# A change to a kernel

A Trainium2 kernel in raw Bass. Each change is traced through the code before it is run; then its result is given, and at the end why.

## The inputs

From the reference program:

~~~python
kernel_name = 'mk_flamingo_gated_d4_seqx_r8_8317c4'
~~~

The reference program's inputs, by name, type and shape:

~~~text
x: float32 [4, 256, 128]
ctx_1024: float32 [4, 256, 128]
mask_1x1xSxS2_ik1: int32 [1, 1, 256, 256]
g_xattn: float32 [4]
g_ffn: float32 [4]
L0_xattn_wq: float32 [128, 128]
L0_xattn_wk: float32 [128, 128]
L0_xattn_wv: float32 [128, 128]
L0_xattn_wo: float32 [128, 128]
L0_ffn_classifier_weight: float32 [40, 128]
L0_ffn_e_score_correction_bias: float32 [40]
L0_ffn_gate_up_proj: float32 [40, 128, 128]
L0_ffn_down_proj: float32 [32, 128, 64]
L1_xattn_Wq: float32 [128, 128]
L1_xattn_bq: float32 [128]
L1_xattn_Wk: float32 [128, 128]
L1_xattn_bk: float32 [128]
L1_xattn_Wv: float32 [128, 128]
L1_xattn_bv: float32 [128]
L1_xattn_Wo: float32 [128, 128]
L1_xattn_bo: float32 [128]
L1_ffn_gate_w: float32 [16, 128]
L1_ffn_w_gate_up: float32 [16, 128, 128]
L1_ffn_w_down: float32 [16, 64, 128]
L1_ffn_shared_w_gate: float32 [352, 128]
L1_ffn_shared_w_up: float32 [352, 128]
L1_ffn_shared_w_down: float32 [128, 352]
L1_ffn_shared_gate_w: float32 [1, 128]
L2_xattn_w_q: float32 [128, 128]
L2_xattn_w_kv: float32 [128, 16]
L2_xattn_w_o: float32 [128, 128]
L2_ffn_ws1: float32 [128, 128]
L2_ffn_bs1: float32 [128]
L2_ffn_ws2: float32 [128, 128]
L2_ffn_bs2: float32 [128]
L2_ffn_We1: float32 [31, 128, 128]
L2_ffn_Be1: float32 [31, 128]
L2_ffn_We2: float32 [31, 128, 128]
L2_ffn_Be2: float32 [31, 128]
L2_ffn_Wr: float32 [128, 31]
L2_ffn_br: float32 [31]
L3_xattn_wq: float32 [128, 128]
L3_xattn_bq: float32 [128]
L3_xattn_wk: float32 [128, 128]
L3_xattn_bk: float32 [128]
L3_xattn_wv: float32 [128, 128]
L3_xattn_bv: float32 [128]
L3_xattn_wo: float32 [128, 128]
L3_xattn_bo: float32 [128]
L3_ffn_Wg: float32 [128, 8]
L3_ffn_W1: float32 [8, 128, 256]
L3_ffn_b1: float32 [8, 256]
L3_ffn_W2: float32 [8, 256, 128]
L3_ffn_b2: float32 [8, 128]
~~~

## The kernel

This version passes the check below. Parts that the changes do not touch are left out, as marked.

~~~python
from contextlib import ExitStack
import numpy as np
import concourse.bass as bass
from concourse import mybir
B, S, D, H, HD = 4, 256, 128, 16, 8
N = B * S
P = 128
NT = N // P
TB = S // P
NHALF, HALF = 2, 512
HGRP = 4
KSLOTS = 3
# ... lines 13 to 28 left out
C_ID, C_DFT, C_INV, C_BLK, C_DPOS, C_IOTA, C_ID3, C_SGN, C_KB, C_BAND = 0, 128, 640, 1408, 1424, 1425, 1433, 1465, 1469, 1472
KB_COL = {1: 0, 2: 2, 3: 1}
WIDE = HGRP * P
BROWS = 2 * WIDE + 2 * P
C_ALL = C_BAND + TB * S
NW, WQ, WK = 4, S // 4, S // 2
# ... lines 35 to 37 left out
def build(nc, t, out):
# ... lines 39 to 41 left out
    with ctx:
# ... lines 43 to 48 left out
        xhi, xlo = sb("xhi", [P, N], f32r), sb("xlo", [P, N], f32r)
        wpair = sb("wpair", [P, 2, 2, GLU_COLS], f32r)
        wqpair = sb("wqpair", [P, 2, WIDE], f32r)
# ... lines 52 to 54 left out
        consts = sb("consts", [P, C_ALL])
# ... lines 56 to 72 left out
        brow = sb("brow", [P, BROWS], f32r)
        ones2 = sb("ones2", [P, HALF], f32r)
# ... lines 75 to 92 left out
        qst = sb("qst", [P, HGRP, N], f32r)
# ... lines 94 to 103 left out
        negmax = sb("negmax", [P, B, TB, H])
        nmpart = sb("nmpart", [P, 4 * B, TB, 2, HGRP], f32r)
# ... lines 106 to 123 left out
        act_first = [oT[:, 0:HALF], oT[:, HALF:N], kfull[:, 0, :], kfull[:, 1, :]]
        row_pair = wqpair[0:2 * EP, :, :]
# ... lines 126 to 131 left out
        umask = consts[:, C_DFT:C_DFT + B * TB * H * 9].rearrange("p (b q n) -> p b q n", b=B, q=TB)
        masked = consts[:, C_BAND:C_BAND + TB * S].bitcast(bf16).rearrange("p (j n) -> p j n", j=4)
# ... lines 134 to 149 left out
        key_hi = {1: qst[:, 0, :], 2: hid_hi[0:HD, 2:4, :].rearrange("p a n -> p (a n)"), 3: qst[:, 2, :]}
        key_lo = {1: qst[:, 1, :], 2: hid_lo[0:HD, 2:4, :].rearrange("p a n -> p (a n)"), 3: qst[:, 3, :]}
        brow_in = pT[0:2, 5:8, :].rearrange("p a n -> p (a n)")[:, 0:BROWS]
        PS = ctx.enter_context(nc.psum_tensor("PS", [P, 8, HALF], f32))
# ... lines 154 to 164 left out
        ln_xlo, wq_split = sem("ln_xlo"), sem("wq_split")
        masks_ready, vall_set, biased = (sem(n) for n in ("masks_ready", "vall_set", "biased"))
        ld_bias, bias_rows, ld_nat, ld_rest = sem("ld_bias"), sem("bias_rows"), sem("ld_nat"), sem("ld_rest")
        kv_mm, kv_hi, kv_rest, kv_out = sem("kv_mm"), sem("kv_hi"), sem("kv_rest"), sem("kv_out")
        k_saved = [None] + [sem(f"k_saved{L}") for L in range(1, 4)]
        v_in = sem("v_in")
# ... lines 171 to 179 stand in the diff
        emask_in, nmstep = sem("emask_in"), sem("nmstep")
        at_nmd = [sem(f"at_nmd{g}") for g in range(4)]
        rt = {n: sem("rt_" + n) for n in ("logits", "shift", "exp", "tab", "tr", "hi", "lo")}
# ... lines 183 to 192 left out
        before = [[sum(len(range(k, ROUTE[M]["ENT"], RING)) for M in range(L)) for k in range(RING)] for L in range(4)]
# ... lines 194 to 197 left out
                  len(range(BY_PE + (k - BY_PE) % RING, ROUTE[L]["ENT"], RING)) for k in range(RING)] for L in range(4)]
        loads_before = [[sum(loads[M][k] for M in range(L)) for k in range(RING)] for L in range(4)]
        U_BANK = (0, 1, 5, 7)
# ... lines 201 to 207 stand in the diff
        k_before = [sum(c[0] == "k" for c in chunks[:n]) for n in range(len(chunks) + 1)]
        keys_done = {1: 2, 3: 9, 2: 11}
        kz_full = {1: [64] * B, 2: [128] + [0] * (B - 1), 3: [192] + [128] * (B - 1)}
# ... lines 211 to 226 stand in the diff
                return PS[:, 2 + part, :]
            return PS[:, 3 if s > 1 and s % 2 == 1 and part == 0 else 6 + part, :]
        def output_bank(L, b, q):
# ... lines 230 to 250 left out
        def _(sp):
            sp.dma_start(x[:, :, :], t["x"]).then_inc(ld_x, 16)
            sp.dma_start(ctx_tok[:, :, :], t["ctx_tok"]).then_inc(ld_ctx, 16)
            sp.dma_start(brow_in, t["brow"]).then_inc(ld_bias, 16)
# ... lines 255 to 271 left out
            def flag_keys():
                sp.wait_ge(kz_set, 10)
                blocks = kz[:, :, :, :].rearrange("p s h n -> p (s h) n")
                for j in range(HGRP):
                    rows = slice(32 * j + SROWS, 32 * j + SROWS + 2)
                    sp.dma_start(blocks[rows, j:KSLOTS * H:HGRP, :].bitcast(f32),
                                 ones2[rows, 0:S].unsqueeze(1).broadcast_to([2, KSLOTS * HGRP, S]).bitcast(f32)).then_inc(kz_flag, 16)
# ... lines 279 to 282 left out
            def shift_windows():
# ... lines 284 to 286 left out
                for n in (1, 2):
                    first = P - WSTART[n]
                    sp.dma_start(win[0:first, :, n, :], win[P - first:P, :, 0, :]).then_inc(v_in, 16)
                    sp.dma_start(win[first:P, :, n, :], win[0:P - first, :, NW - 1, :]).then_inc(v_in, 16)
            def stack_keys(L, batches):
                sp.wait_ge(k_saved[L], 48)
                sp.wait_ge(at["st"], earlier(L)["st"] + max(0, H * (batches[0] - KSLOTS + 1)))
# ... lines 294 to 367 left out
            def attention(L):
                A, pre = at, earlier(L)
                for G in range(4 * B):
                    b, a = divmod(G, 4)
                    sp.wait_ge(A["nmc"], pre["nmc"] + G + 1)
                    for part in range(2):
                        rows = slice(SROWS + part, P, 32)
                        dst = qwin[rows, G, :] if L == 2 else qst[rows, a, b * S:(b + 1) * S]
                        sp.dma_start(dst.bitcast(f32), nmT[part * HGRP:(part + 1) * HGRP, a, :]).then_inc(at_nmd[a], 16)
# ... lines 377 to 394 left out
        def _(pool):
# ... lines 396 to 398 left out
            pool.memset(brow[:, :].bitcast(f32), 0.0).then_inc(set_pool, 1)
            pool.memset(ones2[:, :].bitcast(f32), 1.0).then_inc(set_pool, 1)
            def layer_norm(s):
                for part in range(len(ln_parts(s))):
                    pool.wait_ge(ln_var, ln_count(s, part))
                    c = slice(*ln_parts(s)[part])
                    pool.tensor_tensor(rstd[:, c], veps[:, c], mhalf[:, c], ALU.pow).then_inc(ln_rstd, 1)
            def split_weights(L, glu):
                M, n = mo[L], ROUTE[L]["ENT"]
                ups = 2 * P if glu else P
                def split(step, slot, pair, c, ready):
# ... lines 410 to 413 left out
                    pool.tensor_tensor(wpair[:, pair, 1, c], ring[:, slot, c], wpair[:, pair, 0, c].bitcast(f32),
                                       ALU.subtract).then_inc(ready, 1)
                def hidden_part(e, slot, full, first=False):
# ... lines 417 to 419 left out
                    split(max(2 * e, 1) if first else 2 * e, slot, slot % 2, slice(0, ups), M["wup"])
                def result_part(e, slot, last, first=False):
                    if not first:
                        pool.wait_ge(M["y"], 2 * e - 2 + UP_AHEAD)
                    split(2 * e + (2 if last else 3), slot, slot % 2, slice(ups, ups + P), M["wdown"])
# ... lines 425 to 429 left out
                for e in range(RING):
# ... lines 431 to 433 left out
                    if e == 0:
                        layer_norm(2 * L + 1)
# ... lines 436 to 452 left out
            def split_query_weights(L):
                pool.wait_ge(ld_out[L], 32 if L == 2 else 48)
                if L == 2:
# ... lines 456 to 462 stand in the diff
                                   ALU.subtract).then_inc(wq_split, 1)
            def split_maxima(L):
                for G in range(4 * B):
                    b, g = divmod(G, 4)
                    done = 4 * B * (L - 1) + G
                    nm, part = negmax[:, b, :, 4 * g:4 * g + 4], nmpart[:, G, :, :, :]
                    pool.wait_ge(at["mx"], earlier(L)["mx"] + (2 * G + 2 if L == 2 else 4 * G + 4))
                    if L > 1:
                        pool.wait_ge(at["nmt"], (L - 1) * adds["nmt"])
                    if L == 3:
                        pool.wait_ge(emask_in, G + 1)
                    pool.tensor_copy(part[:, :, 0, :], nm).then_inc(nmstep, 1)
                    pool.wait_ge(nmstep, done + 1)
                    pool.tensor_tensor(part[:, :, 1, :], nm, part[:, :, 0, :].bitcast(f32),
                                       ALU.subtract).then_inc(at["nmp"], 1)
                    pool.wait_ge(at["nmp"], done + 1)
            def output_bias(L):
                if L == 2:
                    return
                n = 0 if L == 1 else 2
                pool.wait_ge(ld_out[L], 48)
                pool.wait_ge(gate_ready, 1)
                pool.tensor_scalar(bo[L][:, :], bo[L][:, :], gtan[:, L:L + 1], None, ALU.mult).then_inc(biased, 1)
                pool.wait_ge(biased, n + 1)
                pool.wait_ge(ln_xn, NT * (2 * L + 1))
                pool.tensor_tensor(x[:, :, :], x[:, :, :], bo[L][:, :].unsqueeze(1).broadcast_to([P, NT, D]),
                                   ALU.add).then_inc(biased, 1)
            for L in range(1, 4):
                pool.memset(vall[L][:, :, :, 8:9], 1.0).then_inc(vall_set, 1)
            for L in range(1, 4):
                pool.memset(vflat[L][:, v_cols[L]:], 0.0).then_inc(vall_set, 1)
            pool.memset(kz[:, 0, 0:H // 2, :].bitcast(f32), 0.0).then_inc(kz_set, 1)
            pool.wait_ge(set_pool, 5)
            layer_norm(0)
            split_weights(0, True)
            for L in range(1, 4):
                split_query_weights(L)
                layer_norm(2 * L)
                output_bias(L)
                split_maxima(L)
                split_weights(L, L < 2)
        @block.tensor
        def _(pe):
            def keep_busy(bank, count):
                for _ in range(count):
                    pe.matmul(PS[:, bank, :], zerob[:, 0:P], zerob[:, :], start=True, stop=True, skip_group_check=True)
            def layer_norm(s, parts=(0, 1)):
                for part in parts:
                    a, z = ln_parts(s)[part]
                    pe.wait_ge(ln_xn, NT * s + z)
                    for k in range(z - a):
                        o = turned(s, part)[:, k * P:(k + 1) * P]
                        if s == 4:
                            o = turned(s, part)[:, k // 2 * S:(k // 2 + 1) * S].rearrange("p (n t q) -> p n t q", n=NW, t=TB)[:, :, k % 2, :]
                        mm = pe.transpose(o, xn[:, a + k, :], ident)
                    mm.then_inc(ln_tr, 1)
            def key_value(n):
# ... lines 520 to 525 left out
                if kind == "k":
                    pe.wait_ge(ld_att[L], 32)
                    mm = pe.matmul(o[0:wk[L].shape[1], :], wk[L][:, :], ctxT[:, hf * HALF:(hf + 1) * HALF], start=True,
                                   stop=False, skip_group_check=True)
                else:
# ... lines 531 to 533 left out
                    pe.matmul(o, ones2[:, 0:P], brow[:, r:r + P].unsqueeze(1).broadcast_to([P, 4, P]),
# ... lines 535 to 557 left out
            def autocorrelation():
# ... lines 559 to 561 left out
                def dft_tokens(src, bank, hf, done):
# ... lines 563 to 566 left out
                    mm.then_inc(done, 1)
                def project(src, bank, w, done):
                    for f in range(2):
# ... lines 570 to 572 left out
                        mm.then_inc(done, 1)
# ... lines 574 to 622 left out
            def route(L, part):
# ... lines 624 to 626 left out
                pe.wait_ge(ln_xlo, ln_count(2 * L + 1, part, 1))
# ... lines 628 to 760 left out
            def attention(L):
                A = at
                pre = earlier(L)
                def keys_of(b, h):
                    return kz[:, b % KSLOTS, h, :]
                def count_masked(b):
                    for q in range(TB):
                        for k in range(TB):
                            mm = pe.matmul(PS[:, U_BANK[b], q * H * 9:(q + 1) * H * 9],
# ... lines 770 to 789 stand in the diff
                    for b in range(2):
                        count_masked(b)
                layer_norm(2 * L, (0,))
# ... lines 793 to 797 left out
                for a in range(HGRP if L == 2 else HGRP - 1):
                    project_queries(0, a, 2 + a)
                if L == 3:
                    count_masked(3)
                    pe.wait_ge(A["ue"], 3)
                if L == 2:
                    layer_norm(4, (1,))
# ... lines 805 to 811 stand in the diff
                        pe.wait_ge(kz_in[b], kz_full[L][b])
                    if v >= 2:
                        pe.wait_ge(A["mx"], pre["mx"] + v - 1)
                    for q in range(TB):
                        mm = pe.matmul(PS[:, v % 2, q * S:(q + 1) * S],
                                       qst[:, h // HGRP, b * S + q * P:b * S + (q + 1) * P], keys_of(b, h),
                                       start=True, stop=True)
                    mm.then_inc(A["s"], 1)
                def window_maxima(v):
                    G, pair = divmod(v, 2)
                    b, n = divmod(G, NW)
                    if n == 0:
                        pe.wait_ge(A["qe"], pre["qe"] + HGRP * (b // 2) + 2 * pair + 2)
                    if v == 0:
                        pe.wait_ge(kz_in[0], kz_full[2][0])
                    if v >= 2:
                        pe.wait_ge(A["mx"], pre["mx"] + v - 1)
                    pe.matmul(PS[:, v % 2, :], identb[:, :], band_q[:, n, :].unsqueeze(1).broadcast_to([P, HGRP, WK]),
                              start=True, stop=False, skip_group_check=True)
                    pe.matmul(PS[:, v % 2, :], qwin[:, G, pair * P:(pair + 1) * P],
                              kz[:, 0, HGRP * b:HGRP * (b + 1), in_window(0, n)], start=False, stop=True,
                              skip_group_check=True).then_inc(A["s"], 1)
                def window_scores(w):
                    G, pair = divmod(w, 2)
                    b, n = divmod(G, NW)
                    if pair == 0:
                        pe.wait_ge(at_nmd[G % 4], 32 * (B * (L - 1) + G // 4 + 1))
                    if w >= 2:
                        pe.wait_ge(A["p"], pre["p"] + w - 1)
                    pe.matmul(PS[:, 2 + w % 2, :], identb[:, :], band_k[:, n, :].unsqueeze(1).broadcast_to([P, 2 * HGRP, WQ]),
                              start=True, stop=False, skip_group_check=True)
                    for jj in range(2):
                        mm = pe.matmul(PS[:, 2 + w % 2, jj * S:(jj + 1) * S], kz[:, 0, HGRP * b + 2 * pair + jj, in_window(0, n)],
                                       qwin[:, G, :], start=False, stop=(jj == 1), skip_group_check=True)
                    mm.then_inc(A["st"], 1)
                def window_values(pair):
                    b = pair // 2
                    pe.wait_ge(A["p"], pre["p"] + 4 * pair + 4)
# ... lines 850 to 856 stand in the diff
                        for j in range(HGRP):
                            mm = pe.matmul(PS[32 * j:32 * j + 32, 4 + n // 2, (n % 2) * S:(n % 2 + 1) * S],
                                           vflat[2][:, 9 * G:9 * G + 32], pT[:, (2 * G + j // 2) % 8, (j % 2) * S:(j % 2 + 1) * S],
                                           start=True, stop=True, skip_group_check=True)
                    mm.then_inc(A["pv"], 1)
                def turn_max(G):
                    pe.wait_ge(A["nmp"], pre["nmp"] + G + 1)
                    if G >= 1:
                        pe.wait_ge(A["nmc"], pre["nmc"] + G)
                    for q in range(TB):
                        mm = pe.transpose(PS[0:2 * HGRP, 6, q * P:(q + 1) * P],
                                          nmpart[:, G, q, :, :].bitcast(f32).rearrange("p a n -> p (a n)"), ident)
                    mm.then_inc(A["nmt"], 1)
                def shifted_scores(w):
                    b, h = divmod(w, H)
# ... lines 872 to 879 left out
                    for k in range(TB):
                        mm = pe.matmul(PS[:, 2 + w % 2, k * S:(k + 1) * S],
                                       keys_of(b, h)[:, k * P:(k + 1) * P], qst[:, h // HGRP, b * S:(b + 1) * S], start=(L == 1), stop=True,
                                       skip_group_check=True)
                    mm.then_inc(A["st"], 1)
                def weigh_values(b, g):
                    pe.wait_ge(A["p"], pre["p"] + H * b + 4 * g + 4)
                    if g == 0:
# ... lines 888 to 894 stand in the diff
                            v = 9 * ((TB * b + k) * H + h)
                            mm = pe.matmul(PS[32 * j:32 * j + 32, 4 + g // 2, (g % 2) * S:(g % 2 + 1) * S],
                                           vflat[L][:, v:v + 32], pT[:, (H * b + h) % 8, k * S:(k + 1) * S],
                                           start=(k == 0), stop=(k == TB - 1), skip_group_check=True)
                    mm.then_inc(A["pv"], 1)
                def turn_outputs(b, q, pair):
                    bank = output_bank(L, b, q)
                    if q == 0 and pair == 0:
                        pe.wait_ge(A["oe"], pre["oe"] + b + 1)
                    if bank == 3:
                        pe.wait_ge(A["p"], pre["p"] + adds_of[L]["p"])
# ... lines 906 to 912 stand in the diff
                        mm.then_inc(A["ot"], 1)
                def turn_normalised(part):
                    a, z = output_parts(L)[part]
                    pe.wait_ge(A["on"], pre["on"] + z)
                    if part == 0:
                        pe.wait_ge(A["mx"], pre["mx"] + adds_of[L]["mx"])
# ... lines 919 to 923 left out
                def project_outputs(part):
                    a, z = output_parts(L)[part]
                    pe.wait_ge(A["fin_e"], pre["fin_e"] + part + 1)
                    if z == NT:
                        pe.wait_ge(A["p"], pre["p"] + adds_of[L]["p"])
# ... lines 929 to 932 left out
                def loop():
                    for p in range(NU + LAG):
                        if p < NU:
                            max_scores(p)
# ... lines 937 to 947 stand in the diff
                            if w >= 5 and w % 4 == 1:
                                weigh_values(*divmod((w - 5) // 4, 4))
# ... lines 950 to 962 left out
                    layer_norm(2 * L + 1, (0,))
# ... lines 964 to 966 left out
                def window_loop():
                    for p in range(NUW + LAGW):
                        if p < NUW:
                            window_maxima(p)
                        if p in (2, 3, 5, 6):
                            a = (2, 3, 5, 6).index(p)
                            project_queries(1, a, 4 + a % 2)
# ... lines 974 to 976 left out
                        if w >= 0:
# ... lines 978 to 980 left out
                            if w in (14, 18, 22, 26, 29, 31):
                                for pair in range(2):
                                    turn_outputs(*divmod((14, 18, 22, 26, 29, 31).index(w), TB), pair)
# ... lines 984 to 1036 left out
        def _(act):
            def layer_norm(s, parts=(0, 1)):
                for part in parts:
                    act.wait_ge(ln_tr, ln_count(s, part, 1))
                    act.activation(xhi[:, columns(s, part)], turned(s, part), ACT.Copy).then_inc(ln_xhi, 1)
            def key_high(n):
# ... lines 1043 to 1045 left out
                act.activation(key_hi[L][:, hf * HALF:(hf + 1) * HALF], PS[0:rows, key_bank(n), :], ACT.Identity,
                               bias=consts[0:rows, col:col + 1]).then_inc(kv_hi, 1)
            def key_low(n):
# ... lines 1049 to 1051 left out
                act.activation(key_lo[L][:, hf * HALF:(hf + 1) * HALF], PS[0:rows, key_bank(n), :], ACT.Identity,
                               bias=consts[0:rows, col:col + 1]).then_inc(kv_out, 1)
            def values(n):
                kind, L, hf = chunks[n]
                act.wait_ge(kv_mm, n + 1)
                if L == 2:
                    act.activation(vall[2][:, :, 0, 0:HD].rearrange("p (b n) d -> p b n d", n=NW)[:, :, 0:NW:NW - 1, :],
                                   PS[:, 6 + n % 2, 0:NT * HD].rearrange("p (b t d) -> p b t d", b=B, d=HD),
                                   ACT.Copy).then_inc(kv_out, 1)
                else:
                    act.activation(vall[L][:, 4 * hf:4 * hf + 4, :, 0:HD],
                                   PS[:, 6 + n % 2, :].rearrange("p (t h d) -> p t h d", t=4, h=H),
                                   ACT.Copy).then_inc(kv_out, 1)
            def spread_picks():
                act.activation(pick.rearrange("k (e f) -> k e f", e=2 * BY_PE),
                               consts[0:2 * EP, C_ID3:C_ID3 + 2 * BY_PE].unsqueeze(2).broadcast_to([2 * EP, 2 * BY_PE, P // 2]),
                               ACT.Copy).then_inc(astep, 1)
# ... lines 1069 to 1080 left out
            def experts(L, glu):
# ... lines 1082 to 1096 left out
                def first_part(u, kept, first=False):
# ... lines 1098 to 1102 left out
                    act.activation(hid_hi[:, kept, :], PS[:, gate_bank(glu, kept), :], ACT.Copy).then_inc(M["hi"], 1)
# ... lines 1104 to 1110 left out
                for hf in range(NHALF):
                    act.wait_ge(rt["tr"], NHALF * L + hf + 1)
                    act.activation(rows_hi[:, hf, :], PS[0:EP, row_bank(L, hf), :], ACT.Copy).then_inc(rt["hi"], 1)
                for hf in range(NHALF):
                    act.wait_ge(rt["lo"], NHALF * L + hf + 1)
                    act.activation(gate_rows[:, hf, :], PS[0:EP, row_bank(L, hf), :], ACT.Copy).then_inc(rows_out, 1)
# ... lines 1117 to 1131 left out
                act.activation(yT[:, 0:HALF], PS[:, 0, :], ACT.Copy, scale=gtan[:, 4 + L:5 + L]).then_inc(y_out, 1)
                act.wait_ge(M["y"], UP_AHEAD + 2 * n)
                act.activation(yT[:, HALF:N], PS[:, 1, :], ACT.Copy, scale=gtan[:, 4 + L:5 + L]).then_inc(y_out, 1)
            def attention(L):
                A, sc = at, SCALE[L]
                pre = earlier(L)
                def take_masked(b):
# ... lines 1139 to 1147 stand in the diff
                    act.wait_ge(A["nmt"], pre["nmt"] + G + 1)
                    if L > 1 or b > 0:
                        act.wait_ge(at_nmd[g], 32 * (B * (L - 1) + b))
                    act.activation(nmT[:, g, :], PS[0:2 * HGRP, 6, 0:TB * P], ACT.Copy).then_inc(A["nmc"], 1)
                    if L == 3 and g == 3:
                        act.activation(emask[:, b, :, :], emask[:, b, :, :], ACT.Exp, scale=sc).then_inc(A["em"], 1)
                def take_normalised(part):
                    a, z = output_parts(L)[part]
                    act.wait_ge(A["fin_t"], pre["fin_t"] + part + 1)
                    act.activation(onT[:, a * P:z * P], PS[:, 0, 0:(z - a) * P], ACT.Copy).then_inc(A["fin_e"], 1)
                def take_outputs(b):
                    act.wait_ge(A["pv"], pre["pv"] + (2 if L == 2 else 4) * (b + 1))
# ... lines 1160 to 1162 left out
                    if L == 2:
                        o = o.rearrange("p (a n q) -> p n a q", a=TB * HGRP, n=NW)
                    act.activation(o, banks(4), ACT.Copy).then_inc(A["oe"], 1)
# ... lines 1166 to 1168 left out
                layer_norm(2 * L, (0,))
                if L == 3:
                    take_masked(2)
                for a in range(HGRP):
                    if L == 3 and a == HGRP - 1:
                        take_masked(3)
                    take_queries(0, a, 2 + a)
# ... lines 1176 to 1187 stand in the diff
                            take_normalised(0 if w == NU - LAG + 2 else 1)
                        exponentiate(w)
                    layer_norm(2 * L + 1, (0,))
                def window_loop():
                    for a in range(HGRP):
                        take_queries(1, a, 4 + a % 2)
                        if a % 2 == 1:
                            copy_max(a // 2)
                    copy_max(2)
                    for w in range(NUW):
                        if w % 2 == 0 and w // 2 + 3 < 4 * B:
                            copy_max(w // 2 + 3)
# ... lines 1200 to 1204 left out
                def exponentiate(w):
                    act.wait_ge(A["st"], pre["st"] + w + 1)
                    if w >= 8:
                        act.wait_ge(A["pv"], pre["pv"] + (w - 8) // 4 + 1)
# ... lines 1209 to 1211 left out
                if L == 2:
                    take_normalised(1)
                    layer_norm(5, (0,))
                    take_normalised(2)
                    layer_norm(5, (1,))
                else:
                    layer_norm(2 * L + 1, (1,))
# ... lines 1219 to 1222 left out
            def zero_keys(first, last):
                blocks = kz[:, 1:KSLOTS, :, :].rearrange("p s h n -> p (s h n)").rearrange("p (c a n) -> p c a n", a=2, n=HALF)
                for c in range(first, last):
                    act.activation(blocks[:, c, :, :], zerob[:, :].unsqueeze(1).broadcast_to([P, 2, HALF]),
                                   ACT.Copy).then_inc(kz_set, 1)
            act.dma_start(consts[:, 0:C_INV], t["consts"][:, 0:C_INV]).then_inc(ld_const, 16)
            act.dma_start(att_w0[:, :], t["att_w0"]).then_inc(ld_att[0], 16)
            act.dma_start(consts[:, C_INV:C_BAND], t["consts"][:, C_INV:]).then_inc(ld_rest, 16)
# ... lines 1231 to 1236 left out
            act.activation(dft_k[:, 0:HALF], PS[:, 0, :], ACT.Copy).then_inc(ac["kine"], 1)
            zero_keys(4, 6)
            act.wait_ge(ac["qin"], 1)
            act.activation(dft_q[:, 0:HALF], PS[:, 2, :], ACT.Copy).then_inc(ac["qine"], 1)
            zero_keys(6, 8)
            for f in range(2):
                act.wait_ge(ac["kfreq"], f + 1)
                act.activation(kfreq[:, f, :], PS[:, 4 + f, :], ACT.Copy).then_inc(ac["kfe"], 1)
            act.wait_ge(ac["z"], 1)
            act.activation(vo[:, :], banks(4), ACT.Copy).then_inc(ac["ze"], 1)
# ... lines 1247 to 1252 left out
            act.activation(vo[:, :], banks(4), ACT.Copy).then_inc(ac["voe"], 1)
# ... lines 1254 to 1256 left out
            act.activation(mixo, PS[:, 0, :], ACT.Copy).then_inc(ac["moe"], 1)
# ... lines 1258 to 1260 left out
            layer_norm(1)
# ... lines 1262 to 1265 left out
            for L in range(1, 4):
                attention(L)
                layer_norm(2 * L + 1, (2,))
# ... lines 1269 to 1271 left out
        def _(dve):
# ... lines 1273 to 1282 left out
            def ln_statistics(s, part):
                c = slice(*ln_parts(s)[part])
                tiles = range(*ln_parts(s)[part])
                run(dve.bn_stats(stats[:, i, :], x[:, i, :]) for i in tiles)
                run(dve.bn_aggr(mv[:, i, :], stats[:, i, :]) for i in tiles)
                dve.tensor_scalar(veps[:, c], mv[:, c, 1], LN_EPS, None, ALU.add).then_inc(ln_var, 1)
            def ln_apply(s, part):
                dve.wait_ge(ln_rstd, ln_count(s, part))
                for i in range(*ln_parts(s)[part]):
                    dve.tensor_scalar(xn[:, i, :], x[:, i, :], mv[:, i, 0:1], rstd[:, i:i + 1],
                                      ALU.subtract, ALU.mult).then_inc(ln_xn, 1)
            def ln_turned(s, parts=(0, 1)):
                for part in parts if s > 0 else ():
                    dve.wait_ge(ln_xhi, ln_count(s, part, 1))
                    c = columns(s, part)
                    dve.tensor_tensor(xlo[:, c], turned(s, part), xhi[:, c].bitcast(f32), ALU.subtract).then_inc(ln_xlo, 1)
            def layer_norm(s, add=None):
                for hf in range(NHALF):
                    if add:
# ... lines 1302 to 1307 stand in the diff
                    ln_turned(s, (0,))
                    ln_apply(s, 1)
                    if s == 1:
                        ln_turned(s, (1,))
                    return
                ln_statistics(s, 1)
                for hf in range(NHALF):
                    ln_apply(s, hf)
# ... lines 1316 to 1323 left out
            def add_half(hf, bank, g, ready, count):
                add_tiles(4 * hf, 4 * hf + 4, PS[:, bank, :], g, ready, count)
            def prepare_routing():
# ... lines 1327 to 1329 left out
                run(dve.tensor_tensor(wrpair[L][:, E[L]:2 * E[L]], wr[L][:, :], wrpair[L][:, 0:E[L]].bitcast(f32),
                                      ALU.subtract) for L in range(4))
            def autocorrelation():
                dve.memset(kz[:, 0, H // 2:H, :].bitcast(f32), 0.0).then_inc(kz_set, 1)
                dve.wait_ge(ld_x, 16)
                layer_norm(0)
# ... lines 1336 to 1339 left out
                dve.tensor_copy(dft_k[:, HALF:N], PS[:, 1, :]).then_inc(ac["kine"], 1)
# ... lines 1341 to 1343 left out
                dve.tensor_scalar(brow[0:2, :], brow_in, consts[0:2, C_SGN + 2:C_SGN + 3], None, ALU.mult).then_inc(bias_rows, 1)
                dve.wait_ge(bias_rows, 1)
                dve.scalar_tensor_tensor(out=brow[0:2, :], in0=brow_in, scalar=consts[0:2, C_SGN + 3:C_SGN + 4],
                                         in1=brow[0:2, :].bitcast(f32), op0=ALU.mult, op1=ALU.add).then_inc(bias_rows, 1)
                dve.wait_ge(ac["qin"], 2)
                dve.tensor_copy(dft_q[:, HALF:N], PS[:, 3, :]).then_inc(ac["qine"], 1)
# ... lines 1350 to 1356 left out
                dve.tensor_tensor(prod[:, 4, :], prod[:, 2, :], prod[:, 3, :], ALU.subtract).then_inc(ac["prod"], 1)
                dve.tensor_copy(eye[:, :], ident).then_inc(set_dve, 1)
                for L in (2, 3):
                    dve.tensor_copy(b2pair[L][:, 0, :], b2[L]).then_inc(set_dve, 1)
                    dve.wait_ge(set_dve, 2 * L)
                    dve.tensor_tensor(b2pair[L][:, 1, :], b2[L], b2pair[L][:, 0, :].bitcast(f32),
                                      ALU.subtract).then_inc(set_dve, 1)
                dve.tensor_copy(pick_one[:, :], consts[0:2 * EP, C_ID3:C_ID3 + EP]).then_inc(set_dve, 1)
# ... lines 1365 to 1371 left out
                dve.tensor_tensor(w0, top, corr8[:, :, 0:1].broadcast_to([P, B, TOPLAGS]), ALU.subtract).then_inc(ac["top"], 1)
# ... lines 1373 to 1390 left out
            def score(L, a, z):
# ... lines 1392 to 1402 left out
                if L > 0:
                    run(dve.max(top8[:, i, :], scores[:, i, 0:SM]) for i in range(a, z))
                    dve.tensor_tensor(shifted[:, a:z, 0:SM], scores[:, a:z, 0:SM],
                                      top8[:, a:z, 0:1].broadcast_to([P, z - a, SM]), ALU.subtract).then_inc(rt["shift"], 1)
# ... lines 1407 to 1411 left out
            def route(L):
# ... lines 1413 to 1422 left out
                if L == 0:
                    link(dve.tensor_reduce(rmax[:, :], shifted[:, :, 0:SM], AX.X, ALU.max))
                    dve.tensor_tensor(shifted[:, :, 0:SM], shifted[:, :, 0:SM],
                                      rmax[:, :].unsqueeze(2).broadcast_to([P, NT, SM]), ALU.subtract).then_inc(rt["shift"], 1)
# ... lines 1427 to 1472 left out
            def experts(L, glu):
                M, n = mo[L], ROUTE[L]["ENT"]
                for hf in range(NHALF):
                    dve.wait_ge(rt["hi"], NHALF * L + hf + 1)
                    dve.tensor_tensor(rows_lo[:, hf, :], PS[0:EP, row_bank(L, hf), :], rows_hi[:, hf, :].bitcast(f32),
                                      ALU.subtract).then_inc(rt["lo"], 1)
# ... lines 1479 to 1481 left out
                def unit(u, e, kept, gate):
# ... lines 1483 to 1500 left out
                    else:
                        dve.wait_ge(gate_in[gate[0]], gate[1])
                        row = gate_slot[gate[0]][:, hf * HALF:(hf + 1) * HALF]
# ... lines 1504 to 1506 left out
                def second_part(u, kept):
                    dve.wait_ge(M["hi"], u + 1)
                    dve.tensor_tensor(hid_lo[:, kept, :], PS[:, gate_bank(glu, kept), :], hid_hi[:, kept, :].bitcast(f32),
                                      ALU.subtract).then_inc(M["lo"], 1)
# ... lines 1511 to 1543 left out
                else:
                    link(dve.tensor_scalar(negfloor[:, :], negfloor[:, :], -3.0e37, 3.0e37, ALU.mult, ALU.add))
                    dve.tensor_scalar(negfloor[:, :], negfloor[:, :], -MASKED / SCALE[3], None, ALU.max).then_inc(masks_ready, 1)
# ... lines 1547 to 1556 stand in the diff
                if L == 2:
                    ln_turned(4, (1,))
                def normalise(b, q):
# ... lines 1560 to 1570 left out
                for v in range(NUW if L == 2 else 0):
                    G, pair = divmod(v, 2)
                    b, n = divmod(G, NW)
                    dve.wait_ge(A["s"], pre["s"] + v + 1)
                    dve.tensor_reduce(negmax[:, b, pair, HGRP * n:HGRP * (n + 1)],
                                      PS[:, v % 2, :].rearrange("p (j k) -> p j k", j=HGRP), AX.X, ALU.max,
                                      negate=True).then_inc(A["mx"], 1)
                    if v in (3, 4, 6, 7):
                        a = (3, 4, 6, 7).index(v)
                        finish_queries(1, a, 4 + a % 2)
                    if v in (25, 29):
                        normalise(0, (25, 29).index(v))
# ... lines 1583 to 1585 left out
                for v in range(0 if L == 2 else NU):
                    b, h = divmod(v, H)
                    dve.wait_ge(A["s"], pre["s"] + v + 1)
                    if L == 1:
                        dve.tensor_reduce(negmax[:, b, :, h], PS[:, v % 2, :].rearrange("p (q k) -> p q k", q=TB),
                                          AX.X, ALU.max, negate=True).then_inc(A["mx"], 1)
                    else:
                        if v >= 2:
                            dve.wait_ge(A["mx"], pre["mx"] + v - 1)
                        for q in range(TB):
                            ins = dve.tensor_tensor_reduce(masked[:, v % 2 * 2 + q, :], PS[:, v % 2, q * S:(q + 1) * S],
                                                           negq[:, q, :], -1.0, negfloor[:, q:q + 1], ALU.add, ALU.min,
                                                           negmax[:, b, q, h:h + 1])
                        ins.then_inc(A["mx"], 1)
                    if L == 3 and h % HGRP == HGRP - 1:
                        dve.wait_ge(A["mx"], pre["mx"] + v + 1)
# ... lines 1602 to 1614 stand in the diff
                    dve.wait_ge(biased, 2 if L == 1 else 4)
                s = 2 * L + 1
                def add_output(part):
                    add_tiles(*output_parts(L)[part], projected(L, part), L, A["fin"], pre["fin"] + part + 1)
                    ln_statistics(s, part)
# ... lines 1620 to 1623 left out
                if L == 2:
                    add_output(0)
                    normalise(B - 2, 1)
                    ln_apply(s, 0)
# ... lines 1628 to 1631 left out
                    ln_turned(s, (0,))
                    for part in (1, 2):
                        ln_apply(s, part)
                    score_first()
                    ln_turned(s, (1,))
                    ln_turned(s, (2,))
                    flag(L, 0, 4)
                else:
                    normalise(B - 2, 1)
                    add_output(0)
                    ln_apply(s, 0)
                    add_output(1)
                    ln_apply(s, 1)
                    ln_turned(s, (0,))
                    for q in range(TB):
                        normalise(B - 1, q)
                    ln_turned(s, (1,))
# ... lines 1649 to 1651 left out
                    ln_apply(s, 2)
                    flag(L, 2, 4)
                    ln_turned(s, (2,))
            autocorrelation()
            layer_norm(1, lambda hf: add_half(hf, 4 + hf, 0, ac["out"], hf + 1))
# ... lines 1657 to 1689 left out
    part, own = np.divmod(np.arange(WQ), 32)
# ... lines 1691 to 1723 left out
    for L, (wq, wk, wv, wo) in att.items():
# ... lines 1725 to 1733 left out
    for L in range(4):
# ... lines 1735 to 1772 left out
~~~

## The check

Each version is built for the chip and then run in the instruction-level simulator with its race detector on. The run must end, and the outputs must be finite and agree with the reference within bounds. A version can fail by a data race, a semaphore race, a deadlock, NaN or inf, wrong values, a read of memory that it has not written, or a refusal by the build. The simulator fills memory that was never written with NaN and refuses most reads of bytes that still belong to an earlier tile.

## Change 1, to the kernel above

~~~diff
--- before.py
+++ after.py
@@ -171,9 +171,9 @@
         kz_set, kz_flag, kz_in = sem("kz_set"), sem("kz_flag"), [sem(f"kz_in{b}") for b in range(B)]
         ac = {n: sem("ac_" + n) for n in ("kin", "kine", "kfreq", "kfe", "qin", "qine", "qfreq", "prod", "corr", "top",
                                           "exp", "mix", "mo", "moe", "z", "ze", "vo", "voe", "out")}
-        adds = dict(q=8, qt=8, qe=8, s=B * H, mx=B * H, nmp=4 * B, nmt=4 * B, nmc=4 * B,
+        adds = dict(q=12, qt=12, qe=12, s=B * H, mx=B * H, nmp=4 * B, nmt=4 * B, nmc=4 * B,
                     st=B * H, p=B * H, pv=4 * B, oe=B, ot=TB * B, on=TB * B, fin_t=3, fin_e=3, fin=3)
-        adds_of = {1: adds, 2: dict(adds, s=2 * B * NW, mx=2 * B * NW, st=2 * B * NW, p=2 * B * NW, pv=2 * B), 3: adds}
+        adds_of = {1: adds, 2: dict(adds, q=8, qt=8, qe=8, s=2 * B * NW, mx=2 * B * NW, st=2 * B * NW, p=2 * B * NW, pv=2 * B), 3: adds}
         def earlier(L):
             return {n: sum(adds_of[M][n] for M in range(1, L)) for n in adds}
         at = {n: sem(f"at_{n}") for n in (*adds, "u", "ue", "em")}
@@ -201,7 +201,7 @@
         LAG = 10
         NU = B * H
         NUW, LAGW = 2 * B * NW, 10
-        Q_AT = (12, 16, 20, 24)
+        Q_AT = (16, 20, 24, 28)
         chunks = ([("k", 1, 0), ("k", 1, 1)] + [("v", L, hf) for L in (1, 3) for hf in range(NHALF)]
                   + [("v", 2, 0), ("k", 3, 0), ("k", 3, 1), ("k", 2, 0), ("k", 2, 1)])
         KV_MIX, KV_LN, KV_V2 = 2, 7, 6
@@ -211,16 +211,18 @@
         def in_window(b, n):
             return slice(b * S + WSTART[n], b * S + WSTART[n] + WK)
         qwin = qst[:, :, :].rearrange("p a n -> p (a n)").rearrange("p (g n) -> p g n", g=4 * B)
-        def queries(L, hf, a):
-            return qwin[:, 8 * hf:8 * hf + 8, a * WQ:(a + 1) * WQ] if L == 2 else qst[:, a, hf * HALF:(hf + 1) * HALF]
+        def queries(L, part, a):
+            return qwin[:, 8 * part:8 * part + 8, a * WQ:(a + 1) * WQ] if L == 2 else qst[:, a, columns(2 * L, part)]
         def ln_parts(s):
-            return ((0, 4), (4, 6), (6, 8)) if s in (3, 5, 7) else ((0, 4), (4, 8))
+            return ((0, 4), (4, 6), (6, 8)) if s in (3, 5, 7) else ((0, 2), (2, 4), (4, 8)) if s in (2, 6) else ((0, 4), (4, 8))
         def ln_count(s, part, first=0):
             return sum(len(ln_parts(M)) for M in range(first, s)) + part + 1
         def columns(s, part):
             a, z = ln_parts(s)[part]
             return slice(a * P, z * P)
         def turned(s, part):
+            if s in (2, 6):
+                return PS[:, 7, :] if part == 2 else PS[:, 6, part * 2 * P:(part + 1) * 2 * P]
             if len(ln_parts(s)) == 3:
                 return PS[:, 1, :] if part == 0 else PS[:, 5 if s == 5 and part == 2 else 4, (part - 1) * 2 * P:part * 2 * P]
             if s == 1:
@@ -456,7 +458,7 @@
                     pool.wait_ge(k_saved[2], 48)
                 pool.wait_ge(mo[L - 1]["lo"], 2 * ROUTE[L - 1]["ENT"])
                 if L > 1:
-                    pool.wait_ge(at["q"], (L - 1) * adds["q"])
+                    pool.wait_ge(at["q"], earlier(L)["q"])
                 pool.tensor_copy(wqpair[:, 0, :], wq[L][:, :]).then_inc(wq_split, 1)
                 pool.wait_ge(wq_split, 2 * L - 1)
                 pool.tensor_tensor(wqpair[:, 1, :], wq[L][:, :], wqpair[:, 0, :].bitcast(f32),
@@ -770,20 +772,21 @@
                                            maskedT[:, k, q * P:(q + 1) * P], vall[3][:, TB * b + k, :, :],
                                            start=(k == 0), stop=(k == TB - 1))
                     mm.then_inc(A["u"], 1)
-                def project_queries(hf, a, bank):
-                    c, w = slice(hf * HALF, (hf + 1) * HALF), wqpair[:, :, a * P:(a + 1) * P]
+                def project_queries(part, a, bank):
+                    c, w = columns(2 * L, part), wqpair[:, :, a * P:(a + 1) * P]
+                    o = PS[:, bank, 0:c.stop - c.start]
                     if a == 0:
-                        pe.wait_ge(ln_xlo, ln_count(2 * L, hf, 1))
-                    if hf == 0 and a == 0:
+                        pe.wait_ge(ln_xlo, ln_count(2 * L, part, 1))
+                    if part == 0 and a == 0:
                         pe.wait_ge(wq_split, 2 * L)
-                    if hf == 1:
-                        pe.wait_ge(A["qe"], pre["qe"] + (a + 3 if L == 2 else a + 4))
-                    pe.matmul(PS[:, bank, :], w[:, 0, :], xhi[:, c], start=True, stop=False)
-                    pe.matmul(PS[:, bank, :], w[:, 0, :], xlo[:, c], start=False, stop=False)
-                    mm = pe.matmul(PS[:, bank, :], w[:, 1, :], xhi[:, c], start=False, stop=(L == 2))
+                    if part > 0:
+                        pe.wait_ge(A["qe"], pre["qe"] + (a + 3 if L == 2 else a + 1 if part == 1 else 2 * HGRP + a))
+                    pe.matmul(o, w[:, 0, :], xhi[:, c], start=True, stop=False)
+                    pe.matmul(o, w[:, 0, :], xlo[:, c], start=False, stop=False)
+                    mm = pe.matmul(o, w[:, 1, :], xhi[:, c], start=False, stop=(L == 2))
                     if L != 2:
                         r = (L // 2) * WIDE + a * P
-                        mm = pe.matmul(PS[:, bank, :], brow[:, r:r + P], ones2[:, :], start=False, stop=True)
+                        mm = pe.matmul(o, brow[:, r:r + P], ones2[:, 0:c.stop - c.start], start=False, stop=True)
                     mm.then_inc(A["q"], 1)
                 if L == 3:
                     pe.wait_ge(masks_ready, 1)
@@ -805,7 +808,7 @@
                 def max_scores(v):
                     b, h = divmod(v, H)
                     if h % HGRP == 0:
-                        pe.wait_ge(A["qe"], pre["qe"] + HGRP * (b // 2) + h // HGRP + 1)
+                        pe.wait_ge(A["qe"], pre["qe"] + HGRP * min(b, 2) + h // HGRP + 1)
                     if L == 1 and v == 0:
                         pe.wait_ge(kz_flag, 64)
                     if h == 0:
@@ -850,7 +853,7 @@
                     if b > 0:
                         pe.wait_ge(A["oe"], pre["oe"] + b)
                     elif pair == 0:
-                        pe.wait_ge(A["qe"], pre["qe"] + adds["qe"])
+                        pe.wait_ge(A["qe"], pre["qe"] + adds_of[L]["qe"])
                         pe.wait_ge(v_in, 64)
                     for G in (2 * pair, 2 * pair + 1):
                         n = G % NW
@@ -888,7 +891,7 @@
                         if b > 0:
                             pe.wait_ge(A["oe"], pre["oe"] + b)
                         else:
-                            pe.wait_ge(A["qe"], pre["qe"] + HGRP)
+                            pe.wait_ge(A["qe"], pre["qe"] + 2 * HGRP)
                     for k in range(TB):
                         for j in range(4):
                             h = 4 * g + j
@@ -906,7 +909,7 @@
                     elif pair == 0 and b + q > 0:
                         pe.wait_ge(A["on"], pre["on"] + TB * b + q)
                     elif pair == 0:
-                        pe.wait_ge(A["qe"], pre["qe"] + adds["qe"])
+                        pe.wait_ge(A["qe"], pre["qe"] + adds_of[L]["qe"])
                     for g in (2 * pair, 2 * pair + 1):
                         mm = pe.transpose(PS[:, bank, g * P:(g + 1) * P], oT[:, g * S + q * P:g * S + (q + 1) * P], ident)
                     if pair == 1:
@@ -937,11 +940,15 @@
                         if p == 1:
                             project_queries(0, HGRP - 1, 2 + HGRP - 1)
                         if p == 2:
+                            layer_norm(2 * L, (1,))
+                        if 4 <= p < 4 + HGRP:
+                            project_queries(1, p - 4, p - 2)
+                        if p == LAG:
                             if L == 3:
                                 pe.wait_ge(A["ue"], B)
-                            layer_norm(2 * L, (1,))
+                            layer_norm(2 * L, (2,))
                         if p in Q_AT:
-                            project_queries(1, Q_AT.index(p), 7)
+                            project_queries(2, Q_AT.index(p), 7)
                         w = p - LAG
                         if w >= 0:
                             shifted_scores(w)
@@ -1139,9 +1146,9 @@
                     act.wait_ge(A["u"], b + 1)
                     act.activation(umask[:, b, :, :], PS[:, U_BANK[b], 0:TB * H * 9].rearrange("p (q n) -> p q n", q=TB),
                                    ACT.Copy).then_inc(A["ue"], 1)
-                def take_queries(hf, a, bank):
-                    act.wait_ge(A["q"], pre["q"] + HGRP * hf + a + 1)
-                    act.activation(queries(L, hf, a), PS[:, bank, :], ACT.Copy,
+                def take_queries(part, a, bank):
+                    act.wait_ge(A["q"], pre["q"] + HGRP * part + a + 1)
+                    act.activation(queries(L, part, a), PS[:, bank, 0:columns(2 * L, part).stop - columns(2 * L, part).start], ACT.Copy,
                                    scale=consts[:, C_SGN:C_SGN + 1]).then_inc(A["qt"], 1)
                 def copy_max(G):
                     b, g = divmod(G, 4)
@@ -1176,12 +1183,17 @@
                 layer_norm(2 * L, (1,))
                 act.activation(warm[:, :], gates[:, 0:1], ACT.Exp).then_inc(astep, 1)
                 def loop():
-                    copy_max(0)
+                    for a in range(HGRP):
+                        take_queries(1, a, 2 + a)
+                        if a == 1:
+                            copy_max(0)
                     for w in range(NU):
                         if w % 4 == 0 and (w + 4) // 4 < 4 * B:
                             copy_max((w + 4) // 4)
+                        if w == 0:
+                            layer_norm(2 * L, (2,))
                         if w + LAG in Q_AT:
-                            take_queries(1, Q_AT.index(w + LAG), 7)
+                            take_queries(2, Q_AT.index(w + LAG), 7)
                         if w >= H + 3 and w % H == 3:
                             take_outputs(w // H - 1)
                         if w in (NU - LAG + 2, NU - LAG + 5):
@@ -1302,6 +1314,13 @@
                         add(hf)
                     if hf == 0:
                         ln_statistics(s, 0)
+                    if hf == 0 and s in (2, 6):
+                        ln_statistics(s, 1)
+                        ln_apply(s, 0)
+                if s in (2, 6):
+                    ln_turned(s, (0,))
+                    ln_apply(s, 1)
+                    return
                 if s > 0:
                     ln_apply(s, 0)
                     ln_statistics(s, 1)
@@ -1547,10 +1566,11 @@
             maskq_f = pT[:, 7, 0:TB * S].rearrange("p (k n) -> p k n", k=TB)
             def attention(L):
                 A, pre = at, earlier(L)
-                def finish_queries(hf, a, bank):
-                    dst = queries(L, hf, a)
-                    dve.wait_ge(A["qt"], pre["qt"] + HGRP * hf + a + 1)
-                    dve.scalar_tensor_tensor(out=dst, in0=PS[:, bank, :], scalar=consts[:, C_SGN + 1:C_SGN + 2],
+                def finish_queries(part, a, bank):
+                    dst = queries(L, part, a)
+                    dve.wait_ge(A["qt"], pre["qt"] + HGRP * part + a + 1)
+                    dve.scalar_tensor_tensor(out=dst, in0=PS[:, bank, 0:columns(2 * L, part).stop - columns(2 * L, part).start],
+                                             scalar=consts[:, C_SGN + 1:C_SGN + 2],
                                              in1=dst.bitcast(f32), op0=ALU.mult, op1=ALU.add).then_inc(A["qe"], 1)
                 for a in range(HGRP if L == 2 else 1):
                     finish_queries(0, a, 2 + a)
@@ -1602,13 +1622,21 @@
                         c = slice(h - 3, h + 1)
                         dve.tensor_scalar(emask[:, b, :, c], negmax[:, b, :, c], MASKED / SCALE[3], 0.0, ALU.add,
                                           ALU.min).then_inc(emask_in, 1)
-                    if v in (1, 5, 7):
-                        a = 1 + (1, 5, 7).index(v)
+                    if v in (1, 2, 4):
+                        a = 1 + (1, 2, 4).index(v)
                         finish_queries(0, a, 2 + a)
+                    if v == 3:
+                        ln_turned(2 * L, (1,))
+                    if 5 <= v < 5 + HGRP:
+                        finish_queries(1, v - 5, v - 3)
                     if v == 9:
-                        ln_turned(2 * L, (1,))
+                        ln_statistics(2 * L, 2)
+                    if v == 11:
+                        ln_apply(2 * L, 2)
+                    if v == 14:
+                        ln_turned(2 * L, (2,))
                     if v - 2 in Q_AT:
-                        finish_queries(1, Q_AT.index(v - 2), 7)
+                        finish_queries(2, Q_AT.index(v - 2), 7)
                     if v >= LAG + H and (v - LAG) % H in (7, 11):
                         normalise((v - LAG) // H - 1, (v - LAG) % H // 11)
                 if L != 2:
~~~

### Trace

1. Hunks in order.
- `adds`: q, qt, qe go from 8 to 12; `adds_of[2]` keeps 8.
- `Q_AT`: (12,16,20,24) to (16,20,24,28).
- `queries`, `ln_parts`, `turned`: for s in (2, 6) the norm has parts (0,2), (2,4), (4,8). Parts 0 and 1 are halves of bank 6, part 2 is bank 7.
- Pool `split_query_weights`: the wait on q uses `earlier(L)["q"]`.
- PE `project_queries`: width by part, qe thresholds by part. `max_scores`, `window_values`, `weigh_values`, `turn_outputs`: new qe thresholds.
- PE `loop`: norm part 1 at p=2, part 1 queries at p=4..7 in banks 2..5, norm part 2 at p=LAG, part 2 queries at `Q_AT` in bank 7.
- ACT: `take_queries` by part; `loop` now takes four part 1 queries with `copy_max(0)` after a==1, and does norm part 2 at w=0.
- DVE `layer_norm`: early return for s in (2, 6) after applying parts 0 and 1. `finish_queries` by part. In the score loop: part 0 queries at v=1,2,4, turned part 1 at v=3, part 1 queries at v=5..8, statistics of part 2 at v=9, apply at v=11, turned at v=14, part 2 queries at v=18,22,26,30.

2. Counts. For L=1, `earlier(1)` is all zero. For L=2, q=12; for L=3, q=20. Pool waits q>=12 and q>=20, the totals PE makes (3*4, then 2*4). For part 2, PE waits qe `2 * HGRP + a`, from 8 to 11. `max_scores` uses `HGRP * min(b, 2)`: b=0 needs 1..4, b=1 needs 5..8, b=2 and 3 need 9..12. Tokens of b=1 are columns 256:512, which part 1 covers. These thresholds agree.

3. Shapes. Parts 0 and 1 have c of 256 columns, `o` is `PS[:, bank, 0:256]`, and the bias operand is `ones2[:, 0:256]`; part 2 has 512. `queries(L, part, a)` gives the same widths, so the ACT and DVE operands match. L=2 keeps two 512-column parts. No operand changes memory kind.

4. Is bank 6 reused too soon between norm parts 0 and 1? PE part 1 waits `ln_xn` >= 16+4=20 for s=2. On DVE, `ln_apply(s, 1)` stands after `ln_turned(s, (0,))`, which itself waits for the ACT copy of part 0. The Trainium skill gives VectorE a strict FIFO queue, and its `ln_xn` steps come after the turned read in that queue. The columns also differ. Nothing fails here before the loop gets going.

5. First trips for L=1. PE at p=0 and p=1 does scores 0 and 1; p=2 does norm part 1. DVE v=1, 2 and 4 finish part 0 queries 1, 2, 3; v=3 makes `xlo` part 1. PE at p=4 waits `ln_xlo`, met once DVE passes v=3, which needs s=4 from p=3. At p=5, 6 and 7 it waits qe 2, 3, 4, given at v=1, 2, 4. All part 1 projections can issue.

6. Does ACT deliver part 1 to DVE? The new ACT lines are `for a in range(HGRP): take_queries(1, a, 2 + a)` and `if a == 1: copy_max(0)`. So `copy_max(0)` stands before `take_queries(1, 2, 4)`. It does `act.wait_ge(A["nmt"], pre["nmt"] + G + 1)`, so nmt>=1. The only increment is PE's `turn_max(0)`, which begins `pe.wait_ge(A["nmp"], pre["nmp"] + G + 1)`, so nmp>=1. That comes from Pool's `split_maxima(1)`.

7. When does Pool reach `split_maxima(1)`? Its order is `split_query_weights(L)`, `layer_norm(2 * L)`, `output_bias(L)`, `split_maxima(L)`. `layer_norm(2)` runs over `range(len(ln_parts(s)))`, now three parts, and for part 2 waits `ln_var` for that part. The only DVE line that raises it is `ln_statistics(2 * L, 2)` at v==9. `output_bias(1)` then also waits `ln_xn` >= NT*3=24, and the last four of those come from `ln_apply(2 * L, 2)` at v==11.

8. Can DVE reach v=9? At v=7 it calls `finish_queries(1, 2, 4)`, which waits qt >= 0+4*1+2+1=7. ACT has given four for part 0 and two for part 1, which is 6; the seventh is `take_queries(1, 2, 4)`, behind `copy_max(0)`. The cycle is: DVE v=7 waits qt 7, ACT waits nmt 1, PE `turn_max(0)` waits nmp 1, Pool waits `ln_var` part 2, DVE gives that at v=9. Wherever the left-out lines call `turn_max(0)`, it cannot complete first. Before the change Pool's norm finished ahead of the score loop, so `copy_max(0)` was free to wait.

9. A second place, independent of that: PE at `p == LAG`, p=10, calls `layer_norm(2 * L, (2,))`, whose wait is `ln_xn` >= NT*2+8=24. Before that DVE has 16+4=20. The four missing come from v==11, whose loop body starts with `dve.wait_ge(A["s"], pre["s"] + v + 1)`, s>=12. `max_scores(11)` issues at p=11, after the blocked wait; by p=10 only 11 scores exist. Could another increment of `ln_xn` help? The printed `ln_apply` is the only line that raises it, and the printed early return leaves part 2 to v==11. This is a cycle on its own.

10. Weighing. The changed counts, shapes and bank halves agree, and no conflict was found ahead of the stall. Both cycles hold on every schedule at L=1, because each engine's waits stand in program order; the one through qt 7 is met first, at v=7, and the one at p=10 would stop the run anyway. The forecast is that the run stalls in the first attention layer and never ends.

Verdict before the run: it deadlocks (chance of passing: 2 in 100).

### Result

The version deadlocked.

~~~text
DeadlockException: Deadlock detected!
simulate(): machine quiescent with 58 timeline(s) still parked — deadlock:
  core 0 I-199: parked on SemWait { wait: SyncWait { sync_type: semaphore, id: 174, ant_name: Some("at_nmc"), wait_mode: sem_ge_imm, wait_value: Some(1), wait_reg: None }, receive_overhead_ns: 0 }
  core 0 I-2243: parked on SemWait { wait: SyncWait { sync_type: semaphore, id: 172, ant_name: Some("at_nmp"), wait_mode: sem_ge_imm, wait_value: Some(1), wait_reg: None }, receive_overhead_ns: 29 }
  core 0 I-5647: parked on SemWait { wait: SyncWait { sync_type: semaphore, id: 173, ant_name: Some("at_nmt"), wait_mode: sem_ge_imm, wait_value: Some(
~~~

## Trying a fix

Steps 7 and 8: `at_nmp` 1 is PE's `turn_max(0)`, `at_nmc` 1 likely SP's; the `at_nmt` line is cut. Step 9 is the second cycle. Part 2's statistics must run at v==0 and its apply at v==3, before either cycle; Pool's bias needs both.

~~~diff
--- before.py
+++ after.py
@@ -1626,12 +1626,11 @@
                         a = 1 + (1, 2, 4).index(v)
                         finish_queries(0, a, 2 + a)
+                    if v == 0:
+                        ln_statistics(2 * L, 2)
                     if v == 3:
                         ln_turned(2 * L, (1,))
+                        ln_apply(2 * L, 2)
                     if 5 <= v < 5 + HGRP:
                         finish_queries(1, v - 5, v - 3)
-                    if v == 9:
-                        ln_statistics(2 * L, 2)
-                    if v == 11:
-                        ln_apply(2 * L, 2)
                     if v == 14:
                         ln_turned(2 * L, (2,))
~~~

DVE reaches v==3 with four scores, all issued by p=3, so Pool gets `ln_var` part 2 and 24 `ln_xn` without qt 7 or score 12. `ln_turned` of part 1 still precedes the apply, so `turn_max(0)` cannot meet its read of bank 6. The left-out call sites of `turn_max` and `turn_outputs` remain a risk, with qe 12 now given at v=30, as does memory that may share `xn`. Passing looks more likely than not. Chance of passing: 70 in 100.

The patched version passed the check.

The run confirms that both cycles are gone, in the simulator and not on a chip. The patch cures the fault: DVE gives part 2's `ln_var` and `ln_xn` by v=3. "Must run at v==0" is too strong, since statistics at v==3, ahead of the apply, also need only four scores. That the apply must run at v==3 is not proved either: how much later it could stand rests on the left-out calls of `turn_max(0)`. It gives up deferring part 2's normalisation to v=9 and v=11, but keeps its transposes and queries late.

## Why change 1 failed

An in-order engine may wait only for what can be supplied without that engine's later instructions. Pool's queue decides it: `layer_norm(2 * L)` and `output_bias(L)` stand before `split_maxima(L)`, so all eight tiles have to be normalised before the first nmp. Before the change no line of the score loop supplied any of them. A chip would hang too (not run): the Trainium skill lists unsatisfiable semaphore waits as a cause of hangs.

The trace in hindsight. The forecast was right. Steps 6 to 8 decided it. "All part 1 projections can issue" in step 5 and "at v=7" in step 10 rest on where the left-out lines call `turn_max(0)`; step 8's conclusion does not, because a stop of PE before `max_scores(7)` would starve DVE of scores instead. The second cycle in step 9 recounts correctly, 20 against 24 and 11 scores against 12, but was not run alone. The patched version removes it as well: the apply at `v == 3` needs 4 scores.

To carry over. When work is moved to a later place in one engine's queue, check every in-order queue that waits on it: here Pool's norm and bias stood before the maxima that ACT needed to let that same loop advance.
